# A change to a kernel

A Trainium2 kernel in raw Bass. Each change is traced through the code before it is run; then its result is given, and at the end why.

## The inputs

From the reference program:

~~~python
kernel_name = 'mk_prb_d1_jaxref_r4_bb15a5'
~~~

The reference program's inputs, by name, type and shape:

~~~text
L0_attn_x: float32 [2, 2048, 256]
L0_attn_w_down_q: float32 [128, 256]
L0_attn_w_down_kv: float32 [128, 256]
L0_attn_w_up_q: float32 [1024, 128]
L0_attn_w_up_k: float32 [1024, 128]
L0_attn_w_up_v: float32 [1024, 128]
L0_attn_w_out: float32 [256, 1024]
L0_attn_ln_scale: float32 [256]
L0_attn_ln_bias: float32 [256]
L0_ffn_router_w: float32 [256, 16]
L0_ffn_w_gate_up: float32 [16, 256, 512]
L0_ffn_w_down: float32 [16, 256, 256]
~~~

## The kernel

This version passes the check below. Parts that the changes do not touch are left out, as marked.

~~~python
from contextlib import ExitStack
import concourse.bass as bass
import numpy as np
from concourse import mybir
ALU = mybir.AluOpType
ACT = mybir.ActivationFunctionType
AX = mybir.AxisListType
F32 = mybir.dt.float32
F32R = mybir.dt.float32r
U32 = mybir.dt.uint32
P = 128
B, S, D = 2, 2048, 256
H, DH = 16, 64
E, F = 16, 256
LATENT = 128
TOKENS = B * S
TILES = TOKENS // P
CH = 512
CT = CH // P
KD = D // P
KT = S // P
QC = S // CH
EPS = 1e-5
SCALE = 1.0 / 8.0
PAIRS = B * H // 2
CHOICES = 2
SLOT_TILES = 80
assert SLOT_TILES >= CHOICES * TOKENS // P + E - 1
def need(eng, semaphore, value):
    if isinstance(value, int) and value <= 0:
        return
    eng.wait_ge(semaphore, value)
def within(n, total):
    return not isinstance(n, int) or 0 <= n < total
class Memory:
    def __init__(self, nc, ctx):
        self.nc, self.ctx = nc, ctx
    def sb(self, name, shape, dtype=F32):
        return self.ctx.enter_context(self.nc.sbuf_tensor(name, shape, dtype))
    def bank(self, name):
        return self.ctx.enter_context(self.nc.psum_tensor(name, [P, CH], F32))
    def sem(self, name):
        return self.ctx.enter_context(self.nc.semaphore(name))
def phase_norm(nc, x, wdq, wdkv, wuv, router, ln_scale, ln_bias, identity, iota, earlier, iota_tiles,
               v_scratch, xn_scratch, acc_scratch, slot_rows, cT, slots, weights, tile_expert):
    chunks = TOKENS // CH
    with ExitStack() as ctx:
# ... lines 48 to 72 left out
        ident = m.sb("ident", [P, P])
# ... lines 74 to 81 left out
        both = m.sb("both", [P, TILES, E])
# ... lines 83 to 123 left out
        BOTH_SET = 9
        VN = 2 * CT
        def rolled(eng, chunk):
            for u in range(2):
                chunk(0, u)
            with eng.Fori(1, chunks // 2) as i:
                for u in range(2):
                    chunk(i, u)
# ... lines 132 to 143 left out
            def chunk(i, u):
                n = 2 * i + u
                need(sp, acc_set, n - 1)
                sp.dma_start(x_in[u][:, :, :], x_t[n]).then_inc(x_loaded[u], 16)
# ... lines 148 to 169 left out
        def _(dve):
            STEPS = 2 * (2 * CT + 1)
# ... lines 172 to 188 left out
            def chunk(i, u):
                n = 2 * i + u
                dve.wait_ge(x_loaded[u], 16 * (i + 1))
                need(dve, turned, 4 * (n - 1))
                need(dve, acc_set, n - 1)
                need(dve, kept[u], 64 * i)
                norm(i, u, 0, x_in[u], xn[u], norm1)
                dve.wait_ge(norm1, CT * (n + 1))
                norm(i, u, 1, xn[u], xn2[u], norm2)
                need(dve, latent, 2 * (n - 1))
                for k in range(KD):
                    dve.wait_ge(turned, 4 * n + 3 + k)
                    nc.vector.tensor_scalar(hT_c[u][:, k, :], t_bank[2 + k][:, :], scale_sb[:, k:k + 1],
                                            bias_sb[:, k:k + 1], ALU.mult, ALU.add).then_inc(evac_h, 1)
                need(dve, kept[u], 64 * i)
                for j in range(CT):
                    dve.wait_ge(v_done, VN * n + 2 * j + 2)
                    nc.vector.tensor_copy(v_c[u][:, H // 2:, j, :], v_bank[1][:, :].rearrange("p (h d) -> p h d", d=DH)).then_inc(v_out_v, 1)
                dve.wait_ge(routed, n + 1)
                nc.vector.tensor_copy(logits[:, bass.ds(CT * n, CT), :],
                                      c_bank[0][:, 0:CT * E].rearrange("p (j e) -> p j e", e=E)).then_inc(routed_out, 1)
# ... lines 210 to 269 left out
        def _(act):
            act.wait_ge(zeros_set, 1)
            for t in range(0, SLOT_TILES, 8):
                act.dma_start(slot_rows[P * t:P * (t + 8), :].rearrange("(p t) d -> p (t d)", p=P), zeros[:, :]).then_inc(cleared, 16)
            def chunk(i, u):
                n = 2 * i + u
                need(act, kept[u], 64 * i)
                need(act, routed, n - 1)
                for k in range(KD):
                    act.wait_ge(turned, 4 * n + 1 + k)
                    nc.scalar.activation(xnT_c[u][:, k, :], t_bank[k][:, :], ACT.Copy).then_inc(evac_x, 1)
                need(act, v_done, VN * (n - 1))
                for k in range(2):
                    act.wait_ge(latent, 2 * n + 1 + k)
                    nc.scalar.activation(c_c[u][:, k, :], c_bank[k][:, :], ACT.Copy).then_inc(latent_out, 1)
                for j in range(CT):
                    act.wait_ge(v_done, VN * n + 2 * j + 1)
                    nc.scalar.activation(v_c[u][:, 0:H // 2, j, :], v_bank[0][:, :].rearrange("p (h d) -> p h d", d=DH), ACT.Copy).then_inc(v_out_s, 1)
            rolled(act, chunk)
            act.wait_ge(gap_set, 1)
            nc.scalar.activation(ratio[:, :], gap[:, :], ACT.Exp).then_inc(ratio_set, 1)
            act.wait_ge(cleared, 16 * (SLOT_TILES // 8))
        @block.gpsimd
        def _(pool):
            def chunk(i, u):
                n = 2 * i + u
                for which in range(2):
                    pool.wait_ge(small, (4 * CT + 2) * n + (which + 1) * (2 * CT + 1))
                    nc.gpsimd.tensor_tensor(rstd[:, which, :], var_eps[:, which, :], minus_half[:, :], ALU.pow
                                            ).then_inc(rstd_set, 1)
                pool.wait_ge(norm1, CT * (n + 1))
                need(pool, kept[u], 64 * i)
                nc.gpsimd.tensor_tensor(res_c[u][:, :, :], x_in[u][:, :, :], xn[u][:, :, :],
                                        ALU.add).then_inc(acc_set, 1)
            nc.gpsimd.memset(zeros[:, :], 0.0).then_inc(zeros_set, 1)
            nc.gpsimd.memset(all_ones[:, :], 1.0).then_inc(half_set, 1)
            nc.gpsimd.memset(minus_half[:, :], -0.5).then_inc(half_set, 1)
            pool.wait_ge(half_set, 2)
            rolled(pool, chunk)
# ... lines 309 to 346 left out
def phase_experts(nc, w_gu, w_dn, w_qk, cos_t, sin_t, identity, xn_scratch, slot_rows, y_rows, qk_scratch,
                  cT, slots, tile_expert):
    PER = 16
    STEPS = PAIRS * 8
    FIRST = STEPS - SLOT_TILES
    assert FIRST % PER == 0 and SLOT_TILES % PER == 0
    with ExitStack() as ctx:
# ... lines 354 to 357 left out
        ident = m.sb("ident2", [P, P])
# ... lines 359 to 365 left out
        STAGES = 4
        stage = [m.sb(f"stage{n}", [P, D]) for n in range(STAGES)]
        rows = [m.sb(f"rows{u}", [P, D]) for u in range(2)]
# ... lines 369 to 402 left out
        def rolled(eng, step):
            def turn(i, tiles):
                for j in range(PER):
                    step(PER * i + j, i, j, tiles)
            turn(0, False)
            with eng.Fori(1, FIRST // PER) as i:
                turn(i, False)
            turn(FIRST // PER, True)
            with eng.Fori(FIRST // PER + 1, STEPS // PER - 1) as i:
                turn(i, True)
            turn(STEPS // PER - 1, True)
            for j in range(3):
                step(STEPS + j, STEPS // PER, j, True)
        def uses(i, j):
            return PER // 2 * i + j // 2 - FIRST // 2
        @block.sync
        def _(sp):
            def load_pair(pair, u):
                sp.dma_start(qk_sb[u][:, :, :], w_qk[pair % (H // 2)]).then_inc(w_in[u], 16)
            def load_rows(f, i, j):
                need(sp, xt_done, f - 1)
                sp.dma_start(rows[j % 2][:, :], slot_rows.rearrange("(t p) d -> t p d", p=P)[f]).then_inc(rows_in[j % 2], 16)
# ... lines 425 to 505 left out
        def _(act):
            act.dma_start(gu_sb[:, :, :, :], w_gu).then_inc(experts_in, 16)
            act.dma_start(dn_sb[:, :, :, :], w_dn).then_inc(experts_in, 16)
            def step(s, i, j, tiles):
                f = s - FIRST
                if within(s - 1, STEPS):
                    v = (j - 1) % 2
                    act.wait_ge(rot_done, s)
                    need(act, lo_done, s - 2)
                    need(act, stored[v], 32 * (8 * i + (j - 1) // 2))
                    nc.scalar.activation(hi[v][:, :], rot[v][:, :], ACT.Copy).then_inc(hi_done, 1)
                if tiles and within(f - 2, SLOT_TILES):
                    act.wait_ge(gt_done, f - 1)
                    need(act, y_done, f - 3)
                    nc.scalar.activation(gatedT[j % 2][:, :, :], gt_bank[:, 0:F].rearrange("p (k t) -> p k t", t=P), ACT.Copy).then_inc(gt_set, 1)
                if tiles and within(f - 1, SLOT_TILES):
                    act.wait_ge(g_done, f)
                    need(act, gated_set, f - 2)
                    nc.scalar.activation(silu[(j - 1) % 2][:, :], gu_bank[(j - 1) % 2][:, 0:F], ACT.Silu).then_inc(silu_done, 1)
            rolled(act, step)
# ... lines 526 to 561 left out
        def _(pool):
            def stage_in(t):
                if t >= STAGES:
                    pool.wait_ge(scattered[t % STAGES], 32 * (t // STAGES))
                pool.dma_start(stage[t % STAGES][:, :], xn_scratch.rearrange("n (j p) d -> (n j) p d", p=P)[t]).then_inc(staged[t % STAGES], 16)
            for t in range(STAGES - 1):
                stage_in(t)
            for t in range(TILES):
                if t + STAGES - 1 < TILES:
                    stage_in(t + STAGES - 1)
                pool.wait_ge(staged[t % STAGES], 16 * (t // STAGES + 1))
                for n in range(CHOICES):
                    nc.gpsimd.indirect_dma_start(slot_rows, bass.IndirectOffsetOnAxis(ap=slots[:, n, t:t + 1], axis=0),
                                                 stage[t % STAGES][:, :], None).then_inc(scattered[t % STAGES], 16)
def phase_attention(nc, identity, w_out, qk_scratch, v_scratch, acc_scratch, y_rows, slots, weights, out):
    HEADS = B * H
    CHUNKS = HEADS * QC
    ST = KT
    with ExitStack() as ctx:
        m = Memory(nc, ctx)
        q_hh = [m.sb(f"q_hh{u}", [P, S], F32R) for u in range(2)]
        q_lm = [m.sb(f"q_lm{u}", [DH + 1, S], F32R) for u in range(2)]
        k_hl = [m.sb(f"k_hl{u}", [P, S], F32R) for u in range(2)]
        k_h1 = [m.sb(f"k_h1{u}", [DH + 1, S], F32R) for u in range(2)]
        v_sb = [m.sb(f"v_sb{u}", [P, KT, DH]) for u in range(2)]
# ... lines 587 to 589 left out
        w_out_sb = m.sb("w_out_sb", [P, H, D])
        probs = [m.sb(f"probs{n}", [P, CH]) for n in range(8)]
        sums = [m.sb(f"sums{n}", [P, CH]) for n in range(2)]
        rsum = m.sb("rsum", [P, CH])
        normed = [m.sb(f"normed{n}", [P, CH]) for n in range(2)]
        maxes = [m.sb(f"maxes{n}", [P, CT, 4]) for n in range(2)]
        neg_max = [m.sb(f"neg_max{n}", [P, CT, DH + 1]) for n in range(2)]
        ident = m.sb("ident3", [P, P])
        ones_sb = m.sb("ones_sb", [P, P])
        s_bank = [m.bank(f"s_bank{n}") for n in range(2)]
        a_bank = [m.bank(f"a_bank{n}") for n in range(2)]
        o_bank = [m.bank(f"o_bank{n}") for n in range(2)]
        m_bank = [m.bank(f"m_bank{n}") for n in range(2)]
        consts_in = m.sem("consts_in")
        consts_set = m.sem("consts_set")
        head_in = [m.sem(f"head_in{u}") for u in range(2)]
        s_done = m.sem("s_done")
        exp_done = m.sem("exp_done")
        a_done = m.sem("a_done")
        max_done = m.sem("max_done")
        negmax_set = m.sem("negmax_set")
        row_done = m.sem("row_done")
        row_set = m.sem("row_set")
        pv_done = m.sem("pv_done")
        add_done = m.sem("add_done")
        l_done = m.sem("l_done")
        rsum_set = m.sem("rsum_set")
        norm_done = m.sem("norm_done")
        op_done = m.sem("op_done")
        acc_done3 = m.sem("acc_done3")
        out_done = m.sem("out_done")
        acc_in = m.sem("acc_in")
        slot_set = m.sem("slot_set")
        fetched = [m.sem(f"fetched{n}") for n in range(CHOICES)]
        passed3 = m.sem("passed3")
        mixed = m.sem("mixed")
        block = ctx.enter_context(nc.Block())
        def rolled(eng, chunk):
            def turn(i, cs):
                for c in cs:
                    chunk(8 * i + c, i, c)
            turn(-1, (6, 7))
            turn(0, range(8))
            with eng.Fori(1, CHUNKS // 8 - 1) as i:
                turn(i, range(8))
            turn(CHUNKS // 8 - 1, range(8))
            turn(CHUNKS // 8, (0, 1))
        @block.sync
        def _(sp):
            sp.dma_start(ident[:, :], identity).then_inc(consts_in, 16)
            for half in range(2):
                sp.dma_start(w_out_sb[DH * half:DH * (half + 1), :, :],
                             w_out.rearrange("(h d) n -> d h n", d=DH)).then_inc(consts_in, 16)
            def load(pair, u):
                rows = slice(DH * u, DH * (u + 1))
                src = qk_scratch[pair]
                for dst, kind in ((k_hl[u][0:DH, :], 2), (k_hl[u][DH:P, :], 3), (q_hh[u][0:DH, :], 0),
                                  (q_hh[u][DH:P, :], 0), (k_h1[u][0:DH, :], 2), (q_lm[u][0:DH, :], 1)):
                    sp.dma_start(dst.bitcast(F32), src[rows, kind, :]).then_inc(head_in[u], 16)
                b, pair_of_b = pair // (H // 2), pair % (H // 2)
                for c in range(QC):
                    sp.dma_start(v_sb[u][:, CT * c:CT * (c + 1), :],
                                 v_scratch[QC * b + c][:, bass.ds(2 * pair_of_b + u, 1), :, :].rearrange("p h j d -> p (h j) d")
                                 ).then_inc(head_in[u], 16)
            load(0, 0)
            sp.dma_start(acc[:, :, :], acc_scratch).then_inc(acc_in, 16)
            load(0, 1)
            with sp.Fori(1, PAIRS) as i:
                for u in range(2):
                    sp.wait_ge(pv_done, 16 * (2 * i + u - 1))
                    load(i, u)
            sp.wait_ge(acc_done3, 2 * CHUNKS)
            sp.wait_ge(mixed, CHUNKS // 2)
            sp.dma_start(out.rearrange("(t p) d -> p t d", p=P), acc[:, :, :]).then_inc(out_done, 16)
            sp.wait_ge(out_done, 16)
        @block.tensor
        def _(pe):
            pe.wait_ge(consts_in, 48)
            pe.wait_ge(consts_set, 7)
            def scores_T(k, i, c, kt):
                u, q = c // 4 % 2, CH * (c % 4)
                keys = slice(P * kt, P * (kt + 1))
                if kt == 0:
                    pe.wait_ge(head_in[u], 160 * (i + 1))
                    pe.wait_ge(row_set, k + 1)
                need(pe, exp_done, 16 * k + kt - 1)
                nc.tensor.matmul(s_bank[kt % 2][:, :], k_hl[u][:, keys], q_hh[u][:, q:q + CH], start=True, stop=False)
                nc.tensor.matmul(s_bank[kt % 2][:, :], k_h1[u][:, keys], q_lm[u][:, q:q + CH], start=False, stop=True
                                 ).then_inc(s_done, 1)
            def scores(k, i, c, n):
                i2, c = (i, c + 2) if c < 6 else (i + 1, c - 6)
                u, q = c // 4 % 2, CH * (c % 4) + P * (n // 4)
                if c % 4 == 0 and n == 0:
                    pe.wait_ge(head_in[u], 160 * (i2 + 1))
                need(pe, max_done, 16 * (k + 2) + n - 1)
                nc.tensor.matmul(a_bank[n % 2][:, :], q_hh[u][:, q:q + P], k_hl[u][:, CH * (n % 4):CH * (n % 4 + 1)],
                                 start=True, stop=True).then_inc(a_done, 1)
            def values(k, i, c, r):
                u = c // 4 % 2
                if r == 0:
                    need(pe, norm_done, k - 1)
                for t in range(4 * r, 4 * r + 4):
                    if t % 2 == 0:
                        pe.wait_ge(exp_done, 16 * k + t + 2)
                    half = t % 2
                    mm = nc.tensor.matmul(o_bank[c % 2][DH * half:DH * (half + 1), :], v_sb[u][:, t, :], probs[t % 8][:, :],
                                          start=(t < 2), stop=(t >= KT - 2))
                mm.then_inc(pv_done, 1)
            def output(k, i, c):
                i, c = (i, c) if c >= 0 else (i - 1, c + 8)
                head = (2 * i + c // 4) % H
                pe.wait_ge(norm_done, k + 1)
                need(pe, row_set, min(k + 3, CHUNKS) if isinstance(k, int) else k + 3)
                for half in range(2):
                    for t in range(2):
                        tile = slice(P * (2 * half + t), P * (2 * half + t + 1))
                        mm = nc.tensor.matmul(m_bank[half][:, D * t:D * (t + 1)], normed[c % 2][:, tile],
                                              w_out_sb[:, bass.ds(head, 1), :].rearrange("p h n -> p (h n)"), start=True, stop=True)
                    mm.then_inc(op_done, 1)
            def chunk(k, i, c):
                for r in range(4):
                    for t in range(4):
                        if within(k, CHUNKS):
                            scores_T(k, i, c, 4 * r + t)
                        if within(k + 2, CHUNKS):
                            scores(k, i, c, 4 * r + t)
                    if r == 0 and within(k - 1, CHUNKS):
                        values(k - 1, i, c - 1, 3)
                    if r > 0 and within(k, CHUNKS):
                        values(k, i, c, r - 1)
                    if r == 0 and within(k - 2, CHUNKS):
                        output(k - 2, i, c - 2)
                    if r == 2 and within(k + 1, CHUNKS):
                        pe.wait_ge(negmax_set, k + 2)
                        need(pe, acc_done3, 2 * (k - 2) + 1)
                        for t in range(CT):
                            mm = nc.tensor.transpose(m_bank[0][0:DH + 1, P * t:P * (t + 1)], neg_max[(c + 1) % 2][:, t, :], ident[:, :])
                        mm.then_inc(row_done, 1)
                    if r == 1 and within(k - 1, CHUNKS):
                        pe.wait_ge(add_done, 15 * k)
                        need(pe, acc_done3, 2 * (k - 2) + 2)
                        nc.tensor.matmul(m_bank[1][:, :], ones_sb[:, :], sums[(c - 1) % 2][:, :], start=True, stop=True
                                         ).then_inc(l_done, 1)
            rolled(pe, chunk)
        @block.scalar
        def _(act):
            def chunk(k, i, c):
                for t in range(ST):
                    if within(k, CHUNKS):
                        if t % 4 == 0:
                            need(act, pv_done, 4 * k + t // 4 - 1)
                        need(act, add_done, 15 * k + max(t - 8, 1) if t >= 8 else 15 * (k - 1) + t + 8)
                        act.wait_ge(s_done, 16 * k + t + 1)
                        nc.scalar.activation(probs[t % 8][:, :], s_bank[t % 2][:, :], ACT.Exp, scale=SCALE).then_inc(exp_done, 1)
                    if t == 11 and within(k + 1, CHUNKS):
                        c1 = (c + 1) % 8
                        act.wait_ge(row_done, k + 2)
                        nc.scalar.activation(q_lm[c1 // 4][DH:DH + 1, CH * (c1 % 4):CH * (c1 % 4 + 1)], m_bank[0][DH:DH + 1, :],
                                             ACT.Copy).then_inc(row_set, 1)
            rolled(act, chunk)
        @block.vector
        def _(dve):
            for n in range(2):
                nc.vector.memset(neg_max[n][:, :, :], 0.0).then_inc(consts_set, 1)
                nc.vector.memset(k_h1[n][DH:DH + 1, :].bitcast(F32), 1.0).then_inc(consts_set, 1)
                nc.vector.memset(q_lm[n][DH:DH + 1, :].bitcast(F32), 0.0).then_inc(consts_set, 1)
            nc.vector.memset(ones_sb[:, :], 1.0).then_inc(consts_set, 1)
            dve.wait_ge(consts_set, 7)
            dve.wait_ge(acc_in, 16)
            def add_output(k, i, c, half):
                i, c = (i, c - 2) if c >= 2 else (i - 1, c + 6)
                tile = TILES // B * (i // (PAIRS // B)) + CT * (c % 4) + 2 * half
                at = acc[:, bass.ds(tile, 2), :]
                dve.wait_ge(op_done, 2 * k + half + 1)
                need(dve, acc_done3, 2 * k + half - 7)
                need(dve, mixed, (8 * i + c + 2) // 2 if isinstance(k, int) else 4 * i + (c + 2) // 2)
                nc.vector.tensor_tensor(at, m_bank[half][:, :].rearrange("p (t n) -> p t n", n=D), at, ALU.add
                                        ).then_inc(acc_done3, 1)
            def chunk(k, i, c):
                for r in range(4):
                    for n in range(4 * r, 4 * r + 4):
                        if within(k + 2, CHUNKS):
                            dve.wait_ge(a_done, 16 * (k + 2) + n + 1)
                            nc.vector.tensor_reduce(maxes[c % 2][:, r, n % 4:n % 4 + 1], a_bank[n % 2][:, :], AX.X, ALU.max
                                                    ).then_inc(max_done, 1)
                        if r == 1 and n % 2 == 1 and within(k - 2, CHUNKS):
                            add_output(k - 2, i, c, n % 4 // 2)
                        if r >= 2 and n % 2 == 1 and within(k - 1, CHUNKS):
                            part = slice(P * ((n - 8) // 2), P * ((n - 8) // 2 + 1))
                            dve.wait_ge(l_done, k)
                            need(dve, norm_done, k - 1)
                            nc.vector.reciprocal(rsum[:, part], m_bank[1][:, part]).then_inc(rsum_set, 1)
                if c % 2 == 1 and within(k, CHUNKS):
                    n, tile = c // 2 % 2, 2 * i + c // 4
                    dve.wait_ge(fetched[n], 16 * (tile + 1))
                    need(dve, acc_done3, 2 * (k - 1))
                    need(dve, mixed, 4 * i + c // 2)
                    at = acc[:, bass.ds(tile, 1), :].rearrange("p t d -> p (t d)")
                    nc.vector.scalar_tensor_tensor(at, y_in[n][:, :], weights[:, n, bass.ds(tile, 1)], at, ALU.mult, ALU.add
                                                   ).then_inc(mixed, 1)
                if within(k + 2, CHUNKS):
                    dve.wait_ge(max_done, 16 * (k + 3))
                    need(dve, row_done, k + 1)
                    nc.vector.tensor_reduce(neg_max[c % 2][:, :, DH:DH + 1], maxes[c % 2][:, :, :], AX.X, ALU.max, negate=True
                                            ).then_inc(negmax_set, 1)
                if within(k - 1, CHUNKS):
                    dve.wait_ge(rsum_set, 4 * k)
                    dve.wait_ge(pv_done, 4 * k)
                    need(dve, op_done, 2 * (k - 2))
                    nc.vector.tensor_tensor(normed[(c - 1) % 2][:, :], o_bank[(c - 1) % 2][:, :], rsum[:, :], ALU.mult
                                            ).then_inc(norm_done, 1)
            rolled(dve, chunk)
        @block.gpsimd
        def _(pool):
            def chunk(k, i, c):
                if not within(k, CHUNKS):
                    return
                if c % 2 == 0:
                    n, tile = c // 2 % 2, 2 * i + c // 4
                    need(pool, mixed, 4 * i + c // 2 - 1)
                    need(pool, fetched[n], 16 * tile)
                    nc.gpsimd.tensor_copy(slot_now[n][:, :], slots[:, n, bass.ds(tile, 1)]).then_inc(slot_set, 1)
                    pool.wait_ge(slot_set, 4 * i + c // 2 + 1)
                    pool.sem_inc(passed3, 1)
                    nc.gpsimd.indirect_dma_start(y_in[n][:, :], None, y_rows, bass.IndirectOffsetOnAxis(ap=slot_now[n][:, :], axis=0)
                                                 ).then_inc(fetched[n], 16)
                total = sums[c % 2]
                need(pool, l_done, k - 1)
                for t in range(1, ST):
                    pool.wait_ge(exp_done, 16 * k + t + 1)
                    need(pool, add_done, 15 * k + t - 1)
                    nc.gpsimd.tensor_tensor(total[:, :], probs[0][:, :] if t == 1 else total[:, :], probs[t % 8][:, :], ALU.add
                                            ).then_inc(add_done, 1)
            rolled(pool, chunk)
def program(nc, x, wdq, wdkv, w_qk, wuv, w_out, ln_scale, ln_bias, router, w_gu, w_dn,
            identity, iota, earlier, iota_tiles, cos_t, sin_t, out):
    def scratch(name, shape):
        return nc.dram_tensor(name, shape, F32).ap()
    v_scratch = scratch("v_scratch", (TOKENS // CH, P, H, CT, DH))
    qk_scratch = scratch("qk_scratch", (PAIRS, P, 4, S))
    xn_scratch = scratch("xn_scratch", (TOKENS // CH, CH, D))
    acc_scratch = scratch("acc_scratch", (P, TILES, D))
    slot_rows = scratch("slot_rows", (SLOT_TILES * P, D))
    y_rows = scratch("y_rows", (SLOT_TILES * P, D))
    with ExitStack() as ctx:
        slots = ctx.enter_context(nc.sbuf_tensor("slots", [P, CHOICES, TILES], U32))
        weights = ctx.enter_context(nc.sbuf_tensor("weights", [P, CHOICES, TILES], F32))
        with ExitStack() as inner:
            cT = inner.enter_context(nc.sbuf_tensor("cT", [P, 2, TOKENS], F32))
            tile_expert = inner.enter_context(nc.sbuf_tensor("tile_expert", [1, SLOT_TILES], mybir.dt.int32))
            phase_norm(nc, x, wdq, wdkv, wuv, router, ln_scale, ln_bias, identity, iota, earlier, iota_tiles,
                       v_scratch, xn_scratch, acc_scratch, slot_rows, cT, slots, weights, tile_expert)
            phase_experts(nc, w_gu, w_dn, w_qk, cos_t, sin_t, identity, xn_scratch, slot_rows, y_rows, qk_scratch,
                          cT, slots, tile_expert)
        phase_attention(nc, identity, w_out, qk_scratch, v_scratch, acc_scratch, y_rows, slots, weights, out)
# ... lines 845 to 851 left out
def kernel(**inputs):
# ... lines 853 to 861 left out
    arrays = {
# ... lines 863 to 874 left out
        "iota": np.tile(np.arange(E, dtype=np.float32), (P, 1)),
# ... lines 876 to 882 left out
    for name, array in arrays.items():
        feeds[f"in_{name}"] = np.ascontiguousarray(array)
        args.append(nc.dram_tensor(f"in_{name}", array.shape, F32, kind="ExternalInput").ap())
    args.append(nc.dram_tensor("out_0", (TOKENS, D), F32, kind="ExternalOutput").ap())
# ... lines 887 to 890 left out
~~~

## The check

Each version is built for the chip and then run in the instruction-level simulator with its race detector on. The run must end, and the outputs must be finite and agree with the reference within bounds. A version can fail by a data race, a semaphore race, a deadlock, NaN or inf, wrong values, a read of memory that it has not written, or a refusal by the build. The simulator fills memory that was never written with NaN and refuses most reads of bytes that still belong to an earlier tile.

## Change 1, to the kernel above

~~~diff
--- before.py
+++ after.py
@@ -574,43 +574,50 @@
                     nc.gpsimd.indirect_dma_start(slot_rows, bass.IndirectOffsetOnAxis(ap=slots[:, n, t:t + 1], axis=0),
                                                  stage[t % STAGES][:, :], None).then_inc(scattered[t % STAGES], 16)
 def phase_attention(nc, identity, w_out, qk_scratch, v_scratch, acc_scratch, y_rows, slots, weights, out):
-    HEADS = B * H
-    CHUNKS = HEADS * QC
-    ST = KT
+    CHUNKS = PAIRS * 8
+    GROUPS = CHUNKS // 2
+    PER = 16
+    ST = 16
+    Q_LOAD, K_LOAD = 6 * 16, 14 * 16
+    ADDS = (5, 6)
+    AFTER = ({0: 1, 1: 1, 3: 2, 4: 3, 5: 4, 7: 5}, {0: 1, 1: 2, 3: 3, 4: 4, 5: 5, 7: 6})
     with ExitStack() as ctx:
         m = Memory(nc, ctx)
         q_hh = [m.sb(f"q_hh{u}", [P, S], F32R) for u in range(2)]
         q_lm = [m.sb(f"q_lm{u}", [DH + 1, S], F32R) for u in range(2)]
-        k_hl = [m.sb(f"k_hl{u}", [P, S], F32R) for u in range(2)]
-        k_h1 = [m.sb(f"k_h1{u}", [DH + 1, S], F32R) for u in range(2)]
-        v_sb = [m.sb(f"v_sb{u}", [P, KT, DH]) for u in range(2)]
+        k_hl = [[m.sb(f"k_hl{w}{u}", [P, S], F32R) for u in range(2)] for w in range(2)]
+        k_h1 = [[m.sb(f"k_h1{w}{u}", [DH + 1, S], F32R) for u in range(2)] for w in range(2)]
+        v_sb = [[m.sb(f"v_sb{w}{u}", [P, KT, DH]) for u in range(2)] for w in range(2)]
         acc = m.sb("acc", [P, TILES, D])
         slot_now = [m.sb(f"slot_now{n}", [P, 1], U32) for n in range(CHOICES)]
         y_in = [m.sb(f"y_in{n}", [P, D]) for n in range(CHOICES)]
-        w_out_sb = m.sb("w_out_sb", [P, H, D])
-        probs = [m.sb(f"probs{n}", [P, CH]) for n in range(8)]
-        sums = [m.sb(f"sums{n}", [P, CH]) for n in range(2)]
+        w_out_sb = m.sb("w_out_sb", [P, H // 2, D])
+        probs = m.sb("probs", [P, 8, CH])
+        pair_sum = [m.sb(f"pair_sum{n}", [P, 2, CH]) for n in range(2)]
+        sums = [m.sb(f"sums{n}", [P, 2, CH]) for n in range(2)]
         rsum = m.sb("rsum", [P, CH])
         normed = [m.sb(f"normed{n}", [P, CH]) for n in range(2)]
         maxes = [m.sb(f"maxes{n}", [P, CT, 4]) for n in range(2)]
         neg_max = [m.sb(f"neg_max{n}", [P, CT, DH + 1]) for n in range(2)]
         ident = m.sb("ident3", [P, P])
-        ones_sb = m.sb("ones_sb", [P, P])
+        ones_sb = m.sb("ones_sb", [P, DH])
         s_bank = [m.bank(f"s_bank{n}") for n in range(2)]
         a_bank = [m.bank(f"a_bank{n}") for n in range(2)]
         o_bank = [m.bank(f"o_bank{n}") for n in range(2)]
         m_bank = [m.bank(f"m_bank{n}") for n in range(2)]
         consts_in = m.sem("consts_in")
         consts_set = m.sem("consts_set")
-        head_in = [m.sem(f"head_in{u}") for u in range(2)]
+        q_in = [m.sem(f"q_in{n}") for n in range(QC)]
+        k_in = [m.sem(f"k_in{w}") for w in range(2)]
         s_done = m.sem("s_done")
         exp_done = m.sem("exp_done")
         a_done = m.sem("a_done")
-        max_done = m.sem("max_done")
+        max_done = [m.sem(f"max_done{n}") for n in range(2)]
         negmax_set = m.sem("negmax_set")
         row_done = m.sem("row_done")
         row_set = m.sem("row_set")
         pv_done = m.sem("pv_done")
+        pair_done = m.sem("pair_done")
         add_done = m.sem("add_done")
         l_done = m.sem("l_done")
         rsum_set = m.sem("rsum_set")
@@ -621,204 +628,256 @@
         acc_in = m.sem("acc_in")
         slot_set = m.sem("slot_set")
         fetched = [m.sem(f"fetched{n}") for n in range(CHOICES)]
-        passed3 = m.sem("passed3")
+        passed3, passed4 = m.sem("passed3"), m.sem("passed4")
         mixed = m.sem("mixed")
         block = ctx.enter_context(nc.Block())
         def rolled(eng, chunk):
             def turn(i, cs):
                 for c in cs:
-                    chunk(8 * i + c, i, c)
-            turn(-1, (6, 7))
-            turn(0, range(8))
-            with eng.Fori(1, CHUNKS // 8 - 1) as i:
-                turn(i, range(8))
-            turn(CHUNKS // 8 - 1, range(8))
-            turn(CHUNKS // 8, (0, 1))
+                    chunk(PER * i + c, i, c)
+            turn(-1, (PER - 3, PER - 2, PER - 1))
+            turn(0, range(PER))
+            with eng.Fori(1, CHUNKS // PER - 1) as i:
+                turn(i, range(PER))
+            turn(CHUNKS // PER - 1, range(PER))
+            turn(CHUNKS // PER, (0, 1))
+        def group(i, c):
+            return PER // 2 * i + c // 2
+        def ahead(i, c, n):
+            return i + (c + n) // PER, (c + n) % PER
+        def adds(i, c, n):
+            return PER // 2 * sum(ADDS) * i + sum(ADDS) * (c // 2) + ADDS[0] * (c % 2) + AFTER[c % 2][n]
         @block.sync
         def _(sp):
+            def load_q(pair, n):
+                at = slice(CH * n, CH * (n + 1))
+                for u in range(2):
+                    src = qk_scratch[pair][DH * u:DH * (u + 1), :, at]
+                    for dst, kind in ((q_hh[u][0:DH, at], 0), (q_hh[u][DH:P, at], 0), (q_lm[u][0:DH, at], 1)):
+                        sp.dma_start(dst.bitcast(F32), src[:, kind, :]).then_inc(q_in[n], 16)
+            def load_k(pair, w):
+                b, pair_of_b = pair // (H // 2), pair % (H // 2)
+                for u in range(2):
+                    src = qk_scratch[pair][DH * u:DH * (u + 1), :, :]
+                    for dst, kind in ((k_hl[w][u][0:DH, :], 2), (k_hl[w][u][DH:P, :], 3), (k_h1[w][u][0:DH, :], 2)):
+                        sp.dma_start(dst.bitcast(F32), src[:, kind, :]).then_inc(k_in[w], 16)
+                    for c in range(QC):
+                        sp.dma_start(v_sb[w][u][:, CT * c:CT * (c + 1), :],
+                                     v_scratch[QC * b + c][:, bass.ds(2 * pair_of_b + u, 1), :, :].rearrange("p h j d -> p (h j) d")
+                                     ).then_inc(k_in[w], 16)
+            load_k(0, 0)
+            for n in range(QC):
+                load_q(0, n)
             sp.dma_start(ident[:, :], identity).then_inc(consts_in, 16)
-            for half in range(2):
-                sp.dma_start(w_out_sb[DH * half:DH * (half + 1), :, :],
-                             w_out.rearrange("(h d) n -> d h n", d=DH)).then_inc(consts_in, 16)
-            def load(pair, u):
-                rows = slice(DH * u, DH * (u + 1))
-                src = qk_scratch[pair]
-                for dst, kind in ((k_hl[u][0:DH, :], 2), (k_hl[u][DH:P, :], 3), (q_hh[u][0:DH, :], 0),
-                                  (q_hh[u][DH:P, :], 0), (k_h1[u][0:DH, :], 2), (q_lm[u][0:DH, :], 1)):
-                    sp.dma_start(dst.bitcast(F32), src[rows, kind, :]).then_inc(head_in[u], 16)
-                b, pair_of_b = pair // (H // 2), pair % (H // 2)
-                for c in range(QC):
-                    sp.dma_start(v_sb[u][:, CT * c:CT * (c + 1), :],
-                                 v_scratch[QC * b + c][:, bass.ds(2 * pair_of_b + u, 1), :, :].rearrange("p h j d -> p (h j) d")
-                                 ).then_inc(head_in[u], 16)
-            load(0, 0)
+            sp.dma_start(w_out_sb[:, :, :], w_out.rearrange("(h p) n -> p h n", p=P)).then_inc(consts_in, 16)
             sp.dma_start(acc[:, :, :], acc_scratch).then_inc(acc_in, 16)
-            load(0, 1)
-            with sp.Fori(1, PAIRS) as i:
-                for u in range(2):
-                    sp.wait_ge(pv_done, 16 * (2 * i + u - 1))
-                    load(i, u)
-            sp.wait_ge(acc_done3, 2 * CHUNKS)
+            load_k(1, 1)
+            def turn(i, last):
+                for w in range(2):
+                    if last and w == 1:
+                        return
+                    for n in range(QC):
+                        sp.wait_ge(s_done, 16 * (PER * i + 8 * w + 2 * n + 2))
+                        sp.sem_inc(passed4, 1)
+                        load_q(2 * i + w + 1, n)
+                    if not last:
+                        sp.wait_ge(pv_done, 4 * (PER * i + 8 * w + 8))
+                        sp.sem_inc(passed4, 1)
+                        load_k(2 * i + w + 2, w)
+            with sp.Fori(0, PAIRS // 2 - 1) as i:
+                turn(i, False)
+            turn(PAIRS // 2 - 1, True)
+            sp.wait_ge(acc_done3, 2 * GROUPS)
             sp.wait_ge(mixed, CHUNKS // 2)
             sp.dma_start(out.rearrange("(t p) d -> p t d", p=P), acc[:, :, :]).then_inc(out_done, 16)
             sp.wait_ge(out_done, 16)
         @block.tensor
         def _(pe):
-            pe.wait_ge(consts_in, 48)
-            pe.wait_ge(consts_set, 7)
-            def scores_T(k, i, c, kt):
-                u, q = c // 4 % 2, CH * (c % 4)
-                keys = slice(P * kt, P * (kt + 1))
-                if kt == 0:
-                    pe.wait_ge(head_in[u], 160 * (i + 1))
-                    pe.wait_ge(row_set, k + 1)
-                need(pe, exp_done, 16 * k + kt - 1)
-                nc.tensor.matmul(s_bank[kt % 2][:, :], k_hl[u][:, keys], q_hh[u][:, q:q + CH], start=True, stop=False)
-                nc.tensor.matmul(s_bank[kt % 2][:, :], k_h1[u][:, keys], q_lm[u][:, q:q + CH], start=False, stop=True
+            pe.wait_ge(consts_in, 32)
+            pe.wait_ge(consts_set, 9)
+            def scores_T(k, i, c, n):
+                w, u, q = c // 8, n % 2, CH * (c // 2 % QC)
+                tile = 8 * (c % 2) + n // 2
+                keys = slice(P * tile, P * (tile + 1))
+                if n == 0 and c % 2 == 0:
+                    pe.wait_ge(row_set, k + 2)
+                need(pe, exp_done, 16 * k + n - 1)
+                nc.tensor.matmul(s_bank[n % 2][:, :], k_hl[w][u][:, keys], q_hh[u][:, q:q + CH], start=True, stop=False)
+                nc.tensor.matmul(s_bank[n % 2][:, :], k_h1[w][u][:, keys], q_lm[u][:, q:q + CH], start=False, stop=True
                                  ).then_inc(s_done, 1)
             def scores(k, i, c, n):
-                i2, c = (i, c + 2) if c < 6 else (i + 1, c - 6)
-                u, q = c // 4 % 2, CH * (c % 4) + P * (n // 4)
-                if c % 4 == 0 and n == 0:
-                    pe.wait_ge(head_in[u], 160 * (i2 + 1))
-                need(pe, max_done, 16 * (k + 2) + n - 1)
-                nc.tensor.matmul(a_bank[n % 2][:, :], q_hh[u][:, q:q + P], k_hl[u][:, CH * (n % 4):CH * (n % 4 + 1)],
+                i, c = ahead(i, c, 3)
+                w, u, slot = c // 8, c % 2, c // 2 % QC
+                q = CH * slot + P * (n // 4)
+                if n == 0 and c % 8 == 0:
+                    pe.wait_ge(k_in[w], K_LOAD * (i + 1))
+                if n == 0 and c % 2 == 0:
+                    pe.wait_ge(q_in[slot], Q_LOAD * (2 * i + w + 1))
+                need(pe, max_done[n % 2], 8 * (k + 3) + n // 2)
+                nc.tensor.matmul(a_bank[n % 2][:, :], q_hh[u][:, q:q + P], k_hl[w][u][:, CH * (n % 4):CH * (n % 4 + 1)],
                                  start=True, stop=True).then_inc(a_done, 1)
             def values(k, i, c, r):
-                u = c // 4 % 2
-                if r == 0:
-                    need(pe, norm_done, k - 1)
-                for t in range(4 * r, 4 * r + 4):
-                    if t % 2 == 0:
-                        pe.wait_ge(exp_done, 16 * k + t + 2)
-                    half = t % 2
-                    mm = nc.tensor.matmul(o_bank[c % 2][DH * half:DH * (half + 1), :], v_sb[u][:, t, :], probs[t % 8][:, :],
-                                          start=(t < 2), stop=(t >= KT - 2))
+                if r == 0 and c % 2 == 0:
+                    need(pe, norm_done, group(i, c) - 1)
+                for n in range(4 * r, 4 * r + 4):
+                    u = n % 2
+                    if u == 0:
+                        pe.wait_ge(exp_done, 16 * k + n + 2)
+                    mm = nc.tensor.matmul(o_bank[c // 2 % 2][DH * u:DH * (u + 1), :], v_sb[c // 8][u][:, 8 * (c % 2) + n // 2, :],
+                                          probs[:, n % 8, :], start=(c % 2 == 0 and n < 2), stop=(c % 2 == 1 and n >= ST - 2))
                 mm.then_inc(pv_done, 1)
             def output(k, i, c):
-                i, c = (i, c) if c >= 0 else (i - 1, c + 8)
-                head = (2 * i + c // 4) % H
-                pe.wait_ge(norm_done, k + 1)
-                need(pe, row_set, min(k + 3, CHUNKS) if isinstance(k, int) else k + 3)
+                i, c = ahead(i, c, -3)
+                pair = (2 * i + c // 8) % (H // 2)
+                pe.wait_ge(norm_done, group(i, c) + 1)
+                need(pe, row_set, min(k + 2, CHUNKS) if isinstance(k, int) else k + 2)
                 for half in range(2):
                     for t in range(2):
                         tile = slice(P * (2 * half + t), P * (2 * half + t + 1))
-                        mm = nc.tensor.matmul(m_bank[half][:, D * t:D * (t + 1)], normed[c % 2][:, tile],
-                                              w_out_sb[:, bass.ds(head, 1), :].rearrange("p h n -> p (h n)"), start=True, stop=True)
+                        mm = nc.tensor.matmul(m_bank[half][:, D * t:D * (t + 1)], normed[c // 2 % 2][:, tile],
+                                              w_out_sb[:, bass.ds(pair, 1), :].rearrange("p h n -> p (h n)"), start=True, stop=True)
                     mm.then_inc(op_done, 1)
             def chunk(k, i, c):
+                g = group(i, c)
                 for r in range(4):
                     for t in range(4):
                         if within(k, CHUNKS):
                             scores_T(k, i, c, 4 * r + t)
-                        if within(k + 2, CHUNKS):
+                        if within(k + 3, CHUNKS):
                             scores(k, i, c, 4 * r + t)
                     if r == 0 and within(k - 1, CHUNKS):
-                        values(k - 1, i, c - 1, 3)
+                        values(k - 1, *ahead(i, c, -1), 3)
                     if r > 0 and within(k, CHUNKS):
                         values(k, i, c, r - 1)
-                    if r == 0 and within(k - 2, CHUNKS):
-                        output(k - 2, i, c - 2)
-                    if r == 2 and within(k + 1, CHUNKS):
-                        pe.wait_ge(negmax_set, k + 2)
-                        need(pe, acc_done3, 2 * (k - 2) + 1)
+                    if r == 0 and c % 2 == 1 and within(g - 1, GROUPS):
+                        output(k, i, c)
+                    if r == 2 and within(k + 2, CHUNKS):
+                        pe.wait_ge(negmax_set, k + 3)
+                        need(pe, row_set, k + 2)
+                        need(pe, acc_done3, 2 * (g - 2 + c % 2) + 1)
                         for t in range(CT):
-                            mm = nc.tensor.transpose(m_bank[0][0:DH + 1, P * t:P * (t + 1)], neg_max[(c + 1) % 2][:, t, :], ident[:, :])
+                            mm = nc.tensor.transpose(m_bank[0][0:DH + 1, P * t:P * (t + 1)], neg_max[c % 2][:, t, :], ident[:, :])
                         mm.then_inc(row_done, 1)
-                    if r == 1 and within(k - 1, CHUNKS):
-                        pe.wait_ge(add_done, 15 * k)
-                        need(pe, acc_done3, 2 * (k - 2) + 2)
-                        nc.tensor.matmul(m_bank[1][:, :], ones_sb[:, :], sums[(c - 1) % 2][:, :], start=True, stop=True
-                                         ).then_inc(l_done, 1)
+                    if r == 1 and c % 2 == 0 and within(g - 1, GROUPS):
+                        pe.wait_ge(add_done, sum(ADDS) * g)
+                        need(pe, acc_done3, 2 * (g - 1))
+                        for u in range(2):
+                            mm = nc.tensor.matmul(m_bank[1][DH * u:DH * (u + 1), :], ones_sb[:, :], sums[(c // 2 - 1) % 2][:, u, :],
+                                                  start=True, stop=True)
+                        mm.then_inc(l_done, 1)
             rolled(pe, chunk)
         @block.scalar
         def _(act):
             def chunk(k, i, c):
-                for t in range(ST):
+                for n in range(ST):
                     if within(k, CHUNKS):
-                        if t % 4 == 0:
-                            need(act, pv_done, 4 * k + t // 4 - 1)
-                        need(act, add_done, 15 * k + max(t - 8, 1) if t >= 8 else 15 * (k - 1) + t + 8)
-                        act.wait_ge(s_done, 16 * k + t + 1)
-                        nc.scalar.activation(probs[t % 8][:, :], s_bank[t % 2][:, :], ACT.Exp, scale=SCALE).then_inc(exp_done, 1)
-                    if t == 11 and within(k + 1, CHUNKS):
-                        c1 = (c + 1) % 8
-                        act.wait_ge(row_done, k + 2)
-                        nc.scalar.activation(q_lm[c1 // 4][DH:DH + 1, CH * (c1 % 4):CH * (c1 % 4 + 1)], m_bank[0][DH:DH + 1, :],
-                                             ACT.Copy).then_inc(row_set, 1)
+                        if n % 4 == 0:
+                            need(act, pv_done, 4 * k + n // 4 - 1)
+                        if n % 2 == 0 and (n >= 8 or not isinstance(k, int) or k > 0):
+                            before, pair = (k, n // 2 - 4) if n >= 8 else (k - 1, n // 2 + 4)
+                            if pair % 4 >= 2:
+                                act.wait_ge(pair_done, 2 * before + pair // 4 + 1)
+                            else:
+                                act.wait_ge(add_done, adds(*(ahead(i, c, 0) if n >= 8 else ahead(i, c, -1)), pair))
+                        act.wait_ge(s_done, 16 * k + n + 1)
+                        nc.scalar.activation(probs[:, n % 8, :], s_bank[n % 2][:, :], ACT.Exp, scale=SCALE).then_inc(exp_done, 1)
+                    if n == 11 and within(k + 2, CHUNKS):
+                        q = CH * (ahead(i, c, 2)[1] // 2 % QC)
+                        act.wait_ge(row_done, k + 3)
+                        nc.scalar.activation(q_lm[c % 2][DH:DH + 1, q:q + CH], m_bank[0][DH:DH + 1, :], ACT.Copy).then_inc(row_set, 1)
             rolled(act, chunk)
         @block.vector
         def _(dve):
             for n in range(2):
                 nc.vector.memset(neg_max[n][:, :, :], 0.0).then_inc(consts_set, 1)
-                nc.vector.memset(k_h1[n][DH:DH + 1, :].bitcast(F32), 1.0).then_inc(consts_set, 1)
                 nc.vector.memset(q_lm[n][DH:DH + 1, :].bitcast(F32), 0.0).then_inc(consts_set, 1)
+                for w in range(2):
+                    nc.vector.memset(k_h1[w][n][DH:DH + 1, :].bitcast(F32), 1.0).then_inc(consts_set, 1)
             nc.vector.memset(ones_sb[:, :], 1.0).then_inc(consts_set, 1)
-            dve.wait_ge(consts_set, 7)
+            dve.wait_ge(consts_set, 9)
             dve.wait_ge(acc_in, 16)
             def add_output(k, i, c, half):
-                i, c = (i, c - 2) if c >= 2 else (i - 1, c + 6)
-                tile = TILES // B * (i // (PAIRS // B)) + CT * (c % 4) + 2 * half
+                g = group(i, c) - 1
+                i1, c1 = ahead(i, c, -3)
+                tile = TILES // B * (i1 // (PAIRS // B // 2)) + CT * (c1 // 2 % QC) + 2 * half
                 at = acc[:, bass.ds(tile, 2), :]
-                dve.wait_ge(op_done, 2 * k + half + 1)
-                need(dve, acc_done3, 2 * k + half - 7)
-                need(dve, mixed, (8 * i + c + 2) // 2 if isinstance(k, int) else 4 * i + (c + 2) // 2)
+                dve.wait_ge(op_done, 2 * g + half + 1)
+                need(dve, acc_done3, 2 * g + half - 7)
+                need(dve, mixed, g + 1)
                 nc.vector.tensor_tensor(at, m_bank[half][:, :].rearrange("p (t n) -> p t n", n=D), at, ALU.add
                                         ).then_inc(acc_done3, 1)
+            def add_pair(k, i, c, n):
+                dve.wait_ge(exp_done, 16 * k + 8 * n + 8)
+                if not isinstance(k, int) or k > 0:
+                    dve.wait_ge(add_done, adds(*ahead(i, c, -1), 4 * n + 3))
+                nc.vector.tensor_tensor(pair_sum[n][:, :, :], probs[:, 4:6, :], probs[:, 6:8, :], ALU.add).then_inc(pair_done, 1)
             def chunk(k, i, c):
+                g = group(i, c)
                 for r in range(4):
                     for n in range(4 * r, 4 * r + 4):
-                        if within(k + 2, CHUNKS):
-                            dve.wait_ge(a_done, 16 * (k + 2) + n + 1)
-                            nc.vector.tensor_reduce(maxes[c % 2][:, r, n % 4:n % 4 + 1], a_bank[n % 2][:, :], AX.X, ALU.max
-                                                    ).then_inc(max_done, 1)
-                        if r == 1 and n % 2 == 1 and within(k - 2, CHUNKS):
-                            add_output(k - 2, i, c, n % 4 // 2)
-                        if r >= 2 and n % 2 == 1 and within(k - 1, CHUNKS):
+                        if within(k + 3, CHUNKS):
+                            dve.wait_ge(a_done, 16 * (k + 3) + n + 1)
+                            nc.vector.tensor_reduce(maxes[(c + 1) % 2][:, r, n % 4:n % 4 + 1], a_bank[n % 2][:, :], AX.X, ALU.max
+                                                    ).then_inc(max_done[n % 2], 1)
+                        if n == 1 and within(k - 1, CHUNKS):
+                            add_pair(k - 1, *ahead(i, c, -1), 1)
+                        if n == 9 and within(k, CHUNKS):
+                            add_pair(k, i, c, 0)
+                        if r == 1 and n % 2 == 1 and c % 2 == 1 and within(g - 1, GROUPS):
+                            add_output(k, i, c, n % 4 // 2)
+                        if r >= 2 and n % 2 == 1 and c % 2 == 0 and within(g - 1, GROUPS):
                             part = slice(P * ((n - 8) // 2), P * ((n - 8) // 2 + 1))
-                            dve.wait_ge(l_done, k)
-                            need(dve, norm_done, k - 1)
+                            dve.wait_ge(l_done, g)
+                            need(dve, norm_done, g - 1)
                             nc.vector.reciprocal(rsum[:, part], m_bank[1][:, part]).then_inc(rsum_set, 1)
                 if c % 2 == 1 and within(k, CHUNKS):
-                    n, tile = c // 2 % 2, 2 * i + c // 4
+                    n, tile = c // 2 % 2, 4 * i + c // 4
                     dve.wait_ge(fetched[n], 16 * (tile + 1))
-                    need(dve, acc_done3, 2 * (k - 1))
-                    need(dve, mixed, 4 * i + c // 2)
+                    need(dve, acc_done3, 2 * g)
+                    need(dve, mixed, g)
                     at = acc[:, bass.ds(tile, 1), :].rearrange("p t d -> p (t d)")
                     nc.vector.scalar_tensor_tensor(at, y_in[n][:, :], weights[:, n, bass.ds(tile, 1)], at, ALU.mult, ALU.add
                                                    ).then_inc(mixed, 1)
-                if within(k + 2, CHUNKS):
-                    dve.wait_ge(max_done, 16 * (k + 3))
-                    need(dve, row_done, k + 1)
-                    nc.vector.tensor_reduce(neg_max[c % 2][:, :, DH:DH + 1], maxes[c % 2][:, :, :], AX.X, ALU.max, negate=True
+                if within(k + 3, CHUNKS):
+                    for n in range(2):
+                        dve.wait_ge(max_done[n], 8 * (k + 4))
+                    need(dve, row_done, k + 2)
+                    nc.vector.tensor_reduce(neg_max[(c + 1) % 2][:, :, DH:DH + 1], maxes[(c + 1) % 2][:, :, :], AX.X, ALU.max, negate=True
                                             ).then_inc(negmax_set, 1)
-                if within(k - 1, CHUNKS):
-                    dve.wait_ge(rsum_set, 4 * k)
+                if c % 2 == 0 and within(g - 1, GROUPS):
+                    dve.wait_ge(rsum_set, 4 * g)
                     dve.wait_ge(pv_done, 4 * k)
-                    need(dve, op_done, 2 * (k - 2))
-                    nc.vector.tensor_tensor(normed[(c - 1) % 2][:, :], o_bank[(c - 1) % 2][:, :], rsum[:, :], ALU.mult
-                                            ).then_inc(norm_done, 1)
+                    need(dve, op_done, 2 * (g - 2))
+                    v = (c // 2 - 1) % 2
+                    nc.vector.tensor_tensor(normed[v][:, :], o_bank[v][:, :], rsum[:, :], ALU.mult).then_inc(norm_done, 1)
             rolled(dve, chunk)
         @block.gpsimd
         def _(pool):
             def chunk(k, i, c):
                 if not within(k, CHUNKS):
                     return
+                g = group(i, c)
                 if c % 2 == 0:
-                    n, tile = c // 2 % 2, 2 * i + c // 4
-                    need(pool, mixed, 4 * i + c // 2 - 1)
+                    n, tile = c // 2 % 2, 4 * i + c // 4
+                    need(pool, mixed, g - 1)
                     need(pool, fetched[n], 16 * tile)
                     nc.gpsimd.tensor_copy(slot_now[n][:, :], slots[:, n, bass.ds(tile, 1)]).then_inc(slot_set, 1)
-                    pool.wait_ge(slot_set, 4 * i + c // 2 + 1)
+                    pool.wait_ge(slot_set, g + 1)
                     pool.sem_inc(passed3, 1)
                     nc.gpsimd.indirect_dma_start(y_in[n][:, :], None, y_rows, bass.IndirectOffsetOnAxis(ap=slot_now[n][:, :], axis=0)
                                                  ).then_inc(fetched[n], 16)
-                total = sums[c % 2]
-                need(pool, l_done, k - 1)
-                for t in range(1, ST):
-                    pool.wait_ge(exp_done, 16 * k + t + 1)
-                    need(pool, add_done, 15 * k + t - 1)
-                    nc.gpsimd.tensor_tensor(total[:, :], probs[0][:, :] if t == 1 else total[:, :], probs[t % 8][:, :], ALU.add
+                    need(pool, l_done, g - 1)
+                total = sums[c // 2 % 2]
+                for pair in ((1, 3, 4, 5, 7) if c % 2 == 0 else (0, 1, 3, 4, 5, 7)):
+                    if pair % 4 == 3:
+                        pool.wait_ge(pair_done, 2 * k + pair // 4 + 1)
+                        term = pair_sum[pair // 4][:, :, :]
+                    else:
+                        pool.wait_ge(exp_done, 16 * k + 2 * pair + 2)
+                        term = probs[:, 2 * (pair % 4):2 * (pair % 4) + 2, :]
+                    first = c % 2 == 0 and pair == 1
+                    need(pool, add_done, adds(i, c, pair) - 1)
+                    nc.gpsimd.tensor_tensor(total[:, :, :], probs[:, 0:2, :] if first else total[:, :, :], term, ALU.add
                                             ).then_inc(add_done, 1)
             rolled(pool, chunk)
 def program(nc, x, wdq, wdkv, w_qk, wuv, w_out, ln_scale, ln_bias, router, w_gu, w_dn,
~~~

### Trace

1. The diff, in order.
   - Constants: CHUNKS = 16·8 = 128, GROUPS = 64, PER = 16, ADDS = (5, 6), AFTER. A chunk is now one query slot and half the keys, both heads interleaved.
   - Buffers: k_hl, k_h1 and v_sb doubled by w; w_out_sb halved; probs becomes one tensor; pair_sum new; sums holds two heads; ones_sb is [P, DH].
   - Semaphores: q_in[4], k_in[2], max_done[2], pair_done, passed4.
   - rolled: starts at k = -3, ends at k = 129.
   - SP: load_q per slot, load_k per pair parity.
   - PE: scores runs three chunks ahead; one output and one l matmul pair per group.
   - ACT: the exp waits on pair_done or add_done; the row copy is two ahead.
   - DVE: add_pair. Pool: pairwise adds.

2. Space in bytes per partition. q_hh and q_lm take 32768, k_hl and k_h1 65536, v_sb 16384, acc 32768, y_in 2048, w_out_sb 8192, probs 16384, pair_sum 8192, sums 8192, rsum and normed 6144, maxes and neg_max 2208, ident and ones_sb 768, slots and weights 512, slot_now 8. The sum is 200104. The Trainium skill's SBUF page gives about 208 KiB usable, 212992, so about 12 KiB remain. PSUM stays at eight banks.

3. Loads. load_k issues 2·(3+4) = 14 DMAs, matching K_LOAD; load_q issues 6, matching Q_LOAD. consts_in is ident plus w_out, 32. consts_set is 2·(1+1+2)+1 = 9. Can a load overwrite live operands? load_q(2i+w+1, n) waits `s_done, 16 * (PER * i + 8 * w + 2 * n + 2)`: for i=0, w=0, n=0 this is 32, both chunks of slot 0. The max matmuls on that slot were issued three chunks earlier, and the skill's tensor page states that MATMULs complete in program order. load_k(2,0) waits pv_done 32, which `values(7, …, 3)` reaches in PE chunk 8, after every score of pair 0. For PE progress, scores of index 16 run in chunk 13, and k_in[0] ≥ 448 depends only on chunk 8. q_in[0] for pair 1 depends on chunk 1 and is needed in chunk 5. Last trip: i=7 loads only queries of pair 15; keys 14 and 15 came from i=6. Each new load starts after the PE passed the former q_in or k_in wait, so no partial increments of two loads can satisfy one wait.

4. Max path. a_bank[n%2] waits max_done[n%2] ≥ 8(k+3)+n//2, exactly the earlier reduces on that bank. maxes[(c+1)%2] has the parity of k+3. Is its old read finished before refilling? PE chunk k-1 waits negmax_set k+2 (index k+1) before issuing index k+3, whose a_done DVE waits on. Closed. neg_max at k+3 waits row_done k+2, covering index k+1. The transpose at k reads index k+2 in neg_max[c%2], after negmax_set k+3. First trips: k=-3 reduces index 0, k=-2 transposes it, and ACT copies it in chunk -2. `scores_T` at k=0 waits row_set 2, both heads' rows. ACT's q_lm[c%2] and ahead(2) slot agree with index k+2.

5. Bank m_bank[0]. Transposes need row_set k+2 and acc_done3 2(g-2+c%2)+1. On odd k the output of g-1 has just been written and the threshold is its half 0; on even k it is g-2. Does PE stall on DVE there? DVE adds half 0 at n=5 of the same chunk, needing from PE a_done up to 16(k+3)+6 and op_done 2(g-1)+1, both already issued. output waits row_set k+2, covering the transpose of chunk k-1; at k=127 and 129 `min` caps it to 128.

6. Bank m_bank[1]. The l matmuls at even k wait acc_done3 2(g-1), both halves of group g-2. Their two outputs sit on partitions 0-63 and 64-127, separate quadrants, so the two start flags do not disturb each other. output waits norm_done g, and the norm waited rsum_set 4g, so the reciprocals have read the bank. rsum waits norm_done g-1 before rewriting.

7. probs and the sums. Even Pool order is 1,3,4,5,7 with pair 0 folded into the first add; odd is 0,1,3,4,5,7. AFTER matches each position. Pairs 2 and 6 are read by add_pair along with 3 and 7. ACT at n=8 and 10 waits the Pool adds of pairs 0 and 1 in chunk k; at n=12 and 14, pair_done 2k+1. At n=0 and 2 it waits pairs 4 and 5 of k-1; at n=4 and 6, pair_done 2k. pair_done order is (0,0)=1, (0,1)=2, (1,0)=3, as DVE issues it. pv_done 4k+n//4-1 covers the values matmul eight slots back. pair_sum[n] is rewritten only after add_done for pair 4n+3 of chunk k-1; c=0 maps to (i-1, 15), then (i-1, 14), correct.

8. Could step 7 form a cycle? ACT n=12 needs add_pair(k,0), at DVE n=9, needing a_done 16(k+3)+10. PE issues that after scores_T 9, needing exp_done 16k+8. Those eight exps do not need it. In even chunks DVE also needs l_done g at n=9, after add_pair; the PE l matmul needs add_done 11g, whose last add needs pair_done from DVE n=1 of that chunk. That add_pair needs exp_done 16k and index 1 of the scores, both available. ACT n=4 of the same chunk needs the same n=1 add. ACT n=11 performs its exp before waiting row_done k+3; PE reaches those transposes after scores_T 11, of this chunk's exps needing only exp_done 16k+10. No cycle.

9. Values and norm. o_bank[g%2] waits norm_done g-1, the former group on that bank. start falls on n=0,1 of the even chunk, one per head half; both chunks accumulate before pv_done 8g. normed waits op_done 2(g-2), covering g-3. w_out rows `(h p)` give 128 rows per head pair, matching partitions DH·u. The sums over pairs keep head n%2 in the matching index.

10. Accumulator. The output tile uses i1//4 for the batch and slot c1//2%4. acc_done3 2g+half-7 is the update four groups before. mixed g+1 here is all the earlier mixes. The mix waits acc_done3 2g and mixed g. Tile 4i+c//4 and n = c//2%2 cover 32 tiles twice, 64 in all, as SP awaits. Pool's gather waits mixed g-1 before reusing slot_now and y_in.

11. End trip. k=128 does values(127,3), add_pair(127,1), the last l and norm; k=129 outputs group 63. add_done totals 11·64 = 704, acc_done3 128.

12. New operands: add_pair and the Pool adds use SBUF only, equal [P,2,CH] shapes, partition 0; ones_sb gives 64 output rows. chunk, step and norm of earlier phases are partly left out but unchanged.

13. No fault stands. The riskiest new access is ACT overwriting probs while DVE and Pool both consume pairs; `act.wait_ge(pair_done, 2 * before + pair // 4 + 1)` and its add_done alternative close it. The forecast is a pass, with remaining risk in builder handling of the new loop expressions.

Verdict before the run: it passes the check (chance of passing: 88 in 100).

### Result

The version passed the check.

## Why change 1 passed

A near version failed with a data race:

~~~text
PsumBankConflict: PSUM bank conflict (core 0): PE WRITE(m_bank0) and the earlier Activation READ(m_bank0) both use PSUM bank 6, partitions 64-95, and nothing orders them: the earlier instruction is Activation instruction #366 and engine PE is only synchronized with Activation instructions through #365.
Prior Instruction I-15841 : ACT Activation wait:S[row_done]>=1 out=[dt.float32r@q_lm0_set+131072:[[2048, 1], [1, 512]]] in=[dt.float32@m_bank0_set+32768:[[512, 1], [1, 512]], 0, 1, 0] func=ActivationFunctionType.Copy  update:S[row_set]++1
[cut]
~~~

From that version to this one:

~~~diff
--- before.py
+++ after.py
@@ -754,4 +754,5 @@
                     if r == 2 and within(k + 2, CHUNKS):
                         pe.wait_ge(negmax_set, k + 3)
+                        need(pe, row_set, k + 2)
                         need(pe, acc_done3, 2 * (g - 2 + c % 2) + 1)
                         for t in range(CT):
~~~

`m_bank[0]` could most easily have broken. PE transposes into it two chunks ahead, and ACT reads row `DH` (partition 64) out of it in the `n == 11` copy. In chunk k PE writes index k+2, so the copy of index k+1 must be complete; `need(pe, row_set, k + 2)` asks for exactly that count.

The near version lacks that line. Its message names the ACT copy waiting `S[row_done]>=1`, the index 0 copy made in chunk -2, and PE synchronized only through the ACT instruction before it. The PE instruction is cut from the message; likely it is the transposes of chunk -1, where the added line asks for `row_set` 1. There `negmax_set` 2 comes from DVE, which never waits on `row_set`, and the `acc_done3` threshold is not positive. From k = 0 on other waits already order the pair: `row_set, k + 2` in `scores_T` on even k, the same count in `output` from k = 3, and at k = 1 the `exp_done` waits behind the chunk 0 copy.

The rule is in the message and in the Trainium skill's PSUM page: two engines may not use one bank and quadrant at once.

On a chip. No chip run of this version is shown, and a pass in the simulator leaves that open.

The trace in hindsight. The forecast was right. Step 5 holds the deciding line: "Transposes need row_set k+2". It then tests the `acc_done3` stall and the `min` cap, but does not run chunk -1, the trip where that wait alone orders ACT's read before PE's write. Step 4 ran the first trips for `neg_max` and the row copy, but not this bank reuse. Step 13 puts the greatest risk in `probs`, while the near version broke at `m_bank[0]`.

The space sum 200104 and the counts 448, 704 and 128 recount correctly. The pass settles, for the simulator, the step 8 doubt about a cycle and the step 13 doubt about the builder and the loop expressions. No step rested on left-out lines.

To carry over. When a pipeline is made to run further ahead through one PSUM bank, run the prologue trips where the other consumers are still skipped, and check that the next PE write itself waits for the previous reader's completion, as their waits may be what ordered it in the steady state.
